# A change to a kernel

A Trainium2 kernel in raw Bass. Each change is traced through the code before it is run; then its result is given, and at the end why.

## The inputs

From the reference program:

~~~python
kernel_name = 'mk_xattn_ffn_d4_seqx_r4_a3c9ac'
~~~

The reference program's inputs, by name, type and shape:

~~~text
x: float32 [1, 2048, 256]
ctx_768: float32 [1, 1601, 192]
mask_BxS2_bf1: bool [1, 1601]
L0_xattn_Wq: float32 [256, 256]
L0_xattn_bq: float32 [256]
L0_xattn_Wkv: float32 [512, 192]
L0_xattn_bkv: float32 [512]
L0_xattn_Wo: float32 [256, 256]
L0_xattn_bo: float32 [256]
L0_ffn_gate_weight: float32 [16, 256]
L0_ffn_expert_up: float32 [16, 256, 128]
L0_ffn_expert_down: float32 [16, 128, 256]
L0_ffn_shared_up: float32 [256, 512]
L0_ffn_shared_down: float32 [512, 256]
L1_xattn_wq: float32 [256, 256]
L1_xattn_bq: float32 [256]
L1_xattn_wk: float32 [192, 256]
L1_xattn_bk: float32 [256]
L1_xattn_wv: float32 [192, 256]
L1_xattn_bv: float32 [256]
L1_xattn_wo: float32 [256, 256]
L1_xattn_bo: float32 [256]
L1_ffn_router_w: float32 [8, 256]
L1_ffn_w1: float32 [8, 1024, 256]
L1_ffn_b1: float32 [8, 1024]
L1_ffn_w2: float32 [8, 256, 1024]
L1_ffn_b2: float32 [8, 256]
L2_xattn_Wq: float32 [256, 256]
L2_xattn_bq: float32 [256]
L2_xattn_Wk: float32 [256, 192]
L2_xattn_bk: float32 [256]
L2_xattn_Wv: float32 [256, 192]
L2_xattn_bv: float32 [256]
L2_xattn_Wo: float32 [256, 256]
L2_xattn_bo: float32 [256]
L2_ffn_Wg: float32 [256, 8]
L2_ffn_bg: float32 [8]
L2_ffn_We: float32 [8, 256, 256]
L2_ffn_be: float32 [8, 256]
L3_xattn_Wq: float32 [256, 256]
L3_xattn_Wk: float32 [192, 256]
L3_xattn_Wv: float32 [192, 256]
L3_xattn_Wo: float32 [256, 256]
L3_ffn_router_w: float32 [256, 16]
L3_ffn_router_b: float32 [16]
L3_ffn_w_gate: float32 [16, 256, 352]
L3_ffn_w_up: float32 [16, 256, 352]
L3_ffn_w_down: float32 [16, 352, 256]
L3_ffn_sw_gate: float32 [256, 352]
L3_ffn_sw_up: float32 [256, 352]
L3_ffn_sw_down: float32 [352, 256]
~~~

## The kernel

This version passes the check below. Parts that the changes do not touch are left out, as marked.

~~~python
import concourse.bass as bass
from concourse import mybir
from contextlib import ExitStack
T, D, S, DC = 2048, 256, 1601, 192
P = 128
NT = T // P
Q = 512
NQ = T // Q
TPQ = Q // P
NK = (S + P - 1) // P
KREM = S - (NK - 1) * P
NG = 4
# ... lines 13 to 23 left out
ATT = [dict(dh=16, pw=32, hpg=4, nsub=1), dict(dh=16, pw=32, hpg=4, nsub=1),
       dict(dh=32, pw=64, hpg=2, nsub=2), dict(dh=16, pw=32, hpg=4, nsub=1)]
# ... lines 26 to 30 left out
class Count:
    def __init__(self, sem, n=0):
        self.sem, self.n, self.it, self.per, self.first = sem, n, None, 0, 0
    def loop(self, it, first, per):
        self.it, self.first, self.per, self.start = it, first, per, self.n
    def end(self, trips):
        assert self.n - self.start == self.per, (self.sem, self.n - self.start, self.per)
        self.n, self.it = self.start + trips * self.per, None
    def step(self, more=1):
        self.n += more
    def at(self, back=0):
        v = self.n - back
        assert v > 0, self.sem
        return v if self.it is None or self.per == 0 else (self.it - self.first) * self.per + v
def chunk_of(n, parts):
    return [n * i // parts for i in range(parts + 1)]
def side_schedule(g, hpg, first, last):
    units = hpg * TPQ
    nxt1 = not (last and g == NG - 1)
    nxt2 = not (last and g >= NG - 2)
    half = units * 3 // 8
    late = [("max", (g + 1) % NG, u, c) for u in range(half, units) for c in range(4)] if nxt1 else []
    early = [("max", (g + 2) % NG, u, c) for u in range(half) for c in range(4)] if nxt2 else []
    jobs = late + early[:6] + ([("turn", (g + 1) % NG)] if nxt1 else []) + early[6:]
# ... lines 55 to 66 stand in the diff
def side_prologue(hpg):
    units = hpg * TPQ
    return max_jobs(0, hpg, 0, units) + [("turn", 0)] + max_jobs(1, hpg, 0, units * 3 // 8)
def projection_order(L, part):
    keys, values = [("key", u) for u in range(8)], [("value", v) for v in range(NK)]
    if L == 0:
        return keys[0:4] if part == 0 else [x for pair in zip(keys[4:8], values[0:4]) for x in pair] + values[4:]
    if L == 2:
        return keys if part == 0 else values
    return [x for pair in zip(keys, values[0:8]) for x in pair] + values[8:] if part == 0 else []
class Staging:
    def __init__(self, counts, landed):
        self.counts, self.landed = counts, landed
        self.last, self.n = [None, None], 0
    def take(self, kind):
        buf, before = self.n % 2, self.last[self.n % 2]
        self.n += 1
        self.counts[kind].step()
        self.landed[kind][buf].step(16)
        self.last[buf] = (self.counts[kind].sem, self.counts[kind].n,
                          self.landed[kind][buf].sem, self.landed[kind][buf].n)
        return buf, before
def build(nc, A, out):
    f32, bf16, u8 = mybir.dt.float32, mybir.dt.bfloat16, mybir.dt.uint8
    u32, i32 = mybir.dt.uint32, mybir.dt.int32
    ALU, ACT, AX = mybir.AluOpType, mybir.ActivationFunctionType, mybir.AxisListType
    q_parts = nc.dram_tensor("q_parts", [3, D, T], bf16, kind="Internal").ap()
# ... lines 94 to 99 stand in the diff
        def sb(name, shape, dt=f32, stack=ctx):
            return stack.enter_context(nc.sbuf_tensor(name, shape, dt))
        def sem(name):
            return ctx.enter_context(nc.semaphore(name))
# ... lines 104 to 107 left out
        ident = sb("ident", [P, P])
# ... lines 109 to 112 left out
        const_rows = sb("const_rows", [65, 4 * Q], bf16)
# ... lines 114 to 132 left out
        WO = sb("wo", [P, NG // 2, D])
        BO = sb("bo", [P, D])
        first = ExitStack()
        with first:
            mask_row_u8 = sb("mask_row_u8", [1, S], u8, first)
        att = ExitStack()
# ... lines 139 to 145 stand in the diff
            V = sb("v", [P, NK, 512], f32, att)
            QS = [sb(f"q_stack{i}", [100, 4, Q], bf16, att) for i in range(4)]
            MX4 = [sb(f"mx4_{i}", [P, 16, 4], f32, att) for i in range(2)]
            MX = [sb(f"mx{i}", [P, 16], f32, att) for i in range(2)]
            MN = sb("m_neg", [16, P], f32, att)
            MR = sb("m_rest", [16, P], f32, att)
            MP = sb("m_part", [16, 4, P], bf16, att)
            QK = [sb(f"qk{i}", [P, Q], f32, att) for i in range(2)]
            QP = [sb(f"qk_part{i}", [P, 3, Q], bf16, att) for i in range(2)]
            XNC = sb("xn_chunk", [P, TPQ, D], f32, att)
# ... lines 156 to 162 stand in the diff
        tab, rows_tab = ExitStack(), ExitStack()
        small, dense, routing, all_l1 = ExitStack(), ExitStack(), ExitStack(), ExitStack()
        def routing_buffers(tag, stack):
# ... lines 166 to 172 left out
        with tab:
# ... lines 174 to 177 left out
            with small:
                WUS = [sb(f"w_up_s{i}", [P, 1024], f32, small) for i in range(2)]
                silu_ffn = ExitStack()
                with silu_ffn:
                    WDS = [sb(f"w_down_s{i}", [P, 1, D], f32, silu_ffn) for i in range(2)]
                    HTS = [sb(f"h_t_s{i}", [P, 1, Q], f32, silu_ffn) for i in range(2)]
# ... lines 184 to 223 left out
        PS = ctx.enter_context(nc.psum_tensor("ps", [P, 8, 512], f32))
# ... lines 225 to 256 left out
        s_ks = [sem(f"s_ks{g}") for g in range(NG)]
        s_kt = [sem(f"s_kt{g}") for g in range(NG)]
# ... lines 259 to 261 left out
        s_sc = sem("s_sc")
        s_pr = sem("s_pr")
# ... lines 264 to 270 stand in the diff
        s_mx = sem("s_mx")
        s_mp = sem("s_mp")
# ... lines 273 to 310 left out
        def ones_of(L, odd):
            dh, pw, hpg = ATT[L]["dh"], ATT[L]["pw"], ATT[L]["hpg"]
            at = dh - odd
            return V[:].rearrange("p k (g e j w) -> p (k g) e j w", e=2, j=hpg, w=pw)[:, :, odd, :, at:at + 1]
        def key_rows(k):
            return P if k < NK - 1 else KREM
        def load_keys(eng, L, g):
            dh, nsub, hpg = ATT[L]["dh"], ATT[L]["nsub"], ATT[L]["hpg"]
            done = s_kt[g] if L in (1, 3) else s_ks[g]
            for i, (part, _) in enumerate(PRODUCTS):
                src = k_parts[part].rearrange("(h d) s -> d h s", d=dh)[:, g * hpg:(g + 1) * hpg, :]
                r, sub = (i, 0) if nsub == 1 else (i % 3, i // 3)
                eng.dma_start(KS[r * dh:(r + 1) * dh, 4 * g + sub:4 * g + 4:nsub, :], src).then_inc(done, 16)
        @block.sync
        def _(sp):
            fences = [0]
            wpad = Count(s_wpad)
            kp, qp = Count(s_kp), Count(s_qp)
            kd, qd = [Count(s) for s in s_kd], [Count(s) for s in s_qd]
# ... lines 330 to 335 stand in the diff
                a = ATT[L]
                dh, pw, hpg = a["dh"], a["pw"], a["hpg"]
                H = D // dh
# ... lines 339 to 342 left out
                if L < 3:
                    keys.append((WK1[DC - P:DC - P + 1, :], A[f"bk{L}"].rearrange("(a n) -> a n", a=1)))
                for dst, src in keys:
                    sp.dma_start(dst, src).then_inc(s_wk, 16)
                loads = [(WQ[:], A[f"wq{L}"].rearrange("(k p) n -> p k n", p=P)),
                         (WV0[:], A[f"wv{L}"][0:P, :]), (WV1[0:DC - P, :], A[f"wv{L}"][P:DC, :])]
                loads.append((WO[:], A[f"wo{L}"].rearrange("(a p) n -> p a n", p=P)))
                if L < 3:
                    loads += [(BQ[:], A[f"bq{L}"].rearrange("(m p) -> p m", p=P)),
                              (WV1[DC - P:DC - P + 1, :], A[f"bv{L}"].rearrange("(a n) -> a n", a=1)),
                              (BO[:], A[f"bo{L}"].partition_broadcast(P))]
                for dst, src in loads:
                    sp.dma_start(dst, src, allow_slow_non_contiguous=True).then_inc(s_wa, 16)
            def load_constant_rows(L):
# ... lines 357 to 360 left out
                for row, src in rows:
                    sp.dma_start(KS[row:row + 1, :, :], src.unsqueeze(1).to_broadcast([1, 16, S]))\
                      .then_inc(s_ksc, 16)
            def store_key_parts(u):
# ... lines 365 to 368 left out
                n = min(Q, S - c * Q)
                dst = k_parts[:, m * P:(m + 1) * P, c * Q:c * Q + n].rearrange("r p t -> p r t")
                sp.dma_start(dst, QP[buf][:, :, 0:n]).then_inc(s_kd[buf], 16)
                kd[buf].step(16)
            def store_query_parts(c, m):
# ... lines 374 to 376 left out
                dst = q_parts[:, m * P:(m + 1) * P, c * Q:(c + 1) * Q].rearrange("r p t -> p r t")
# ... lines 378 to 383 left out
            def load_queries(L, t, buf):
                a = ATT[L]
                dh, hpg = a["dh"], a["hpg"]
                c, g = (t, 0) if isinstance(t, int) else t
                cols = bass.ts(c, Q)
                dst = QS[buf]
                if a["nsub"] == 1:
                    for row, (_, part) in enumerate(PRODUCTS):
                        src = q_parts[part].rearrange("(h d) t -> d h t", d=dh)[:, g * hpg:(g + 1) * hpg, cols]
                        sp.dma_start(dst[row * dh:(row + 1) * dh, :, :], src).then_inc(s_ql[buf], 16)
                else:
                    for row, (_, part) in enumerate(PRODUCTS):
                        src = q_parts[part].rearrange("(h d) t -> d h t", d=dh)[:, g * hpg:(g + 1) * hpg, cols]
# ... lines 397 to 402 stand in the diff
                mp.step()
                sp.wait_ge(s_mp, mp.at())
# ... lines 405 to 409 left out
                src = m_parts[:, 0:units * P].rearrange("r (j x) -> r j x", x=Q)
                sp.dma_start(QS[g][96:100, 0:4:a["nsub"], :], src).then_inc(s_mr, 16)
# ... lines 412 to 416 left out
            for c in range(1, NQ):
# ... lines 418 to 423 left out
            for L in range(4):
# ... lines 425 to 427 left out
                if L >= 2:
                    sp.dma_start(GB[:, L, 0:E], A[f"gb{L}"].partition_broadcast(P)).then_inc(s_gl, 16)
# ... lines 430 to 433 left out
            wait_landed(kd)
            load_keys(sp, 0, 0)
# ... lines 436 to 441 stand in the diff
                load_queries(L, (0, 1), 1)
                store_query_parts(0, 1)
# ... lines 444 to 452 left out
                for d in range(1, NQ):
# ... lines 454 to 457 left out
                pairs = NK * a["hpg"] // 2
                def iteration(it, first, last):
                    for g in range(NG):
                        if not (first and g == 0):
                            pv.step(pairs)
                        if not (last and g > 0):
                            if not (first and g == 0):
                                sp.wait_ge(s_pv, pv.at())
# ... lines 466 to 471 stand in the diff
                for it in range(1, NQ - 1):
# ... lines 473 to 478 stand in the diff
                if L < 3:
                    load_attention_weights(L + 1)
# ... lines 481 to 489 left out
                    def at(name):
                        return A[name][bass.ds(e, 1)].rearrange("a p x -> (a p) x")
# ... lines 492 to 602 left out
            sp.wait_ge(s_out, 16 * NQ)
        @block.gpsimd
        def _(pool):
# ... lines 606 to 619 left out
            def link(ins):
                n[0] += 1
                ins.then_inc(s_const, 1)
                pool.wait_ge(s_const, n[0])
# ... lines 624 to 662 left out
            for L in range(4):
# ... lines 664 to 681 left out
                if L < 3:
                    wa.step(16 * 7)
                    pool.wait_ge(s_wa, wa.at())
                    pool.wait_ge(s_xn, NQ * L + L + 1)
# ... lines 686 to 705 left out
                if L in (1, 3):
                    pool.dma_start(x_place.rearrange("(a p) d -> p a d", p=P),
                                   zeros[:].unsqueeze(1).to_broadcast([P, PLACES // P, D])).then_inc(s_z, 16)
# ... lines 709 to 720 left out
                if L in (1, 3):
# ... lines 722 to 731 left out
                    if L == 1:
                        for e in range(EARLY):
                            pool.wait_ge(s_we[e], 32)
                            pool.sem_inc(s_wr, 1)
# ... lines 736 to 743 left out
                        for e in range(EARLY, 8):
                            pool.wait_ge(s_we[e], 32)
                            pool.sem_inc(s_wr, 1)
# ... lines 747 to 766 left out
        def _(act):
            act.sem_inc(s_hr, HR_FREE)
            act.sem_inc(s_yf, YF_FREE)
            act.sem_inc(s_y, Y_FREE)
            fences = [0]
            stat_c, xt, xtc = Count(s_stat), Count(s_xt), Count(s_xtc)
            kj, qj, bq = Count(s_kj), Count(s_qj), Count(s_bq)
# ... lines 774 to 780 stand in the diff
            fence(act, fences)
            def root():
# ... lines 783 to 785 left out
            def copy_turned(chunks, bank):
                for c in chunks:
                    xt.step()
                    act.wait_ge(s_xt, xt.at())
                    for half in range(2):
                        act.activation(xnT[:, half, c * Q:(c + 1) * Q], PS[:, bank + 2 * (c % 2) + half, :],
                                       ACT.Copy).then_inc(s_xtc, 1)
            def take(kind):
                buf, before = staged.take(kind)
# ... lines 795 to 798 left out
            def copy_keys(u):
                n = min(Q, S - u % 4 * Q)
# ... lines 801 to 803 left out
                act.activation(QK[buf][:, 0:n], PS[:, u % 2, 0:n], ACT.Copy)
                act.activation(QP[buf][:, 0, 0:n], PS[:, u % 2, 0:n], ACT.Copy).then_inc(s_kc, 1)
            def copy_values(L, v):
                dh, pw = ATT[L]["dh"], ATT[L]["pw"]
# ... lines 808 to 812 left out
                r, hpg = key_rows(v), ATT[L]["hpg"]
# ... lines 814 to 827 left out
            for L in range(4):
                a = ATT[L]
                dh, pw, hpg, nsub = a["dh"], a["pw"], a["hpg"], a["nsub"]
# ... lines 831 to 836 left out
                act.activation(BQS[:], BQ[:], ACT.Copy, scale=scale).then_inc(s_bq, 1)
# ... lines 838 to 850 left out
                for d in range(1, NQ):
                    xt.step()
                    act.wait_ge(s_xt, xt.at())
                    for half in range(2):
                        act.activation(xnT[:, half, d * Q:(d + 1) * Q], PS[:, half, :], ACT.Copy).then_inc(s_xtc, 1)
# ... lines 856 to 862 left out
                pair = [0]
                def exps(k):
                    r = key_rows(k)
                    bias = mask_col if L == 3 else None
                    for j in range(npair):
                        b = pair[0] % 2
                        sc.step()
                        act.wait_ge(s_sc, sc.at())
                        if pv.n > 3:
                            act.wait_ge(s_pv, pv.at(3))
                        pv.step()
                        act.activation(PR[pair[0] % 4][0:r, :, :], PS[0:r, 2 * b:2 * b + 2, :], ACT.Exp,
                                       bias=mask_col[0:r, k:k + 1] if L == 3 else zero_col[0:r, :],
                                       scale=1.0).then_inc(s_pr, 1)
                        pair[0] += 1
                def copy_sums(g):
                    o.step(NK * npair)
                    act.wait_ge(s_pv, o.at())
                    if ot.n > 1:
# ... lines 882 to 911 stand in the diff
                E, ft = f["E"], f["ft"]
                PB = (routing_small if L in (0, 2) else routing_large)["prob"]
                combT = combT_small if L == 2 else combT_l1
                root()
                copy_turned(range(NQ), 0)
# ... lines 917 to 921 left out
                if L in (1, 2):
                    for c in range(NQ):
                        ctc.step()
                        act.wait_ge(s_ct, ctc.at())
                        act.activation(combT[:, c * Q:(c + 1) * Q], PS[0:8, c % 2, :], ACT.Copy).then_inc(s_ctc, 1)
                if L == 2:
                    dn.step(4 * NT)
                elif L == 1:
# ... lines 930 to 945 left out
                else:
                    job = [0]
                    def expert(par):
                        for c in range(NQ):
                            for t, rows in enumerate(ft):
# ... lines 951 to 958 left out
                                else:
                                    if t == 0:
                                        if dn.n > TPQ:
                                            act.wait_ge(s_y, dn.at(TPQ))
# ... lines 963 to 980 left out
                    else:
                        def routed(par):
                            tr.step()
                            act.wait_ge(s_tr, tr.at())
                            act.activation(XT[par][:], PS[:, 6:8, 0:CAP], ACT.Copy).then_inc(s_te, 1)
# ... lines 986 to 1005 left out
        def _(dve):
# ... lines 1007 to 1014 left out
            os_ = Count(s_os)
            lg, ex = Count(s_lg), Count(s_ex)
# ... lines 1017 to 1023 stand in the diff
            def link(ins):
                ins.then_inc(s_v, 1)
                v.step()
                dve.wait_ge(s_v, v.at())
            def masks():
                dve.wait_ge(s_mask, 3 * 16)
                link(dve.memset(mask_col[:], 0.0))
                for r, lo, hi in ((P, 0, NK - 1), (KREM, NK - 1, NK)):
                    link(dve.tensor_copy(mask_col[0:r, lo:hi], mask_u8[0:r, lo:hi]))
                    link(dve.tensor_scalar(mask_col[0:r, lo:hi], mask_col[0:r, lo:hi], 1.0, -MASKED,
                                           ALU.subtract, ALU.mult))
                link(dve.tensor_scalar(mask_row, mask_row_u8[:], 1.0, -MASKED, ALU.subtract, ALU.mult))
            def statistics():
# ... lines 1037 to 1039 left out
                dve.tensor_scalar(mv[:, :, 1], mv[:, :, 1], EPS, None, ALU.add).then_inc(s_stat, 1)
                std.step()
                dve.wait_ge(s_std, std.at())
                link(dve.reciprocal(rstd[:], rstd[:]))
            def statistics_ahead():
                statistics()
                dve.sem_inc(s_rs, 1)
            def normalized(c, into):
                for i in range(TPQ):
                    t = c * TPQ + i
                    last = dve.tensor_scalar(into[i], X[:, t, :], mv[:, t, 0:1], rstd[:, t:t + 1],
                                             ALU.subtract, ALU.mult)
# ... lines 1052 to 1080 left out
            for L in range(4):
                a = ATT[L]
                dh, pw, hpg, nsub = a["dh"], a["pw"], a["hpg"], a["nsub"]
# ... lines 1084 to 1101 left out
                scale = 0.25 if dh == 16 else 32.0 ** -0.5
                njob = [0]
                nd = TPQ * hpg
                def side(job, it):
                    bank = 5 + njob[0] % 3
                    njob[0] += 1
                    sj.step()
                    if job[0] == "turn":
                        if md.n > 0:
                            dve.wait_ge(s_md, md.at())
                        md.step(16)
                    dve.wait_ge(s_sj, sj.at())
                    if job[0] == "max":
                        _, g, u, c = job
                        ins = dve.reduce_max(MX4[g % 2][:, u, c:c + 1], PS[:, bank, 0:CK[c]], AX.X)
                        ins.then_inc(s_sf, 1)
                        if u == units - 1 and c == 3:
                            dve.wait_ge(s_sf, sf.at())
                            dve.reduce_max(MX[g % 2][:, 0:units], MX4[g % 2][:, 0:units, :], AX.X).then_inc(s_mx, 1)
                    elif job[0] == "turn":
                        neg, rest = MN[0:units, :], MR[0:units, :]
                        dve.tensor_scalar(neg, PS[0:units, bank, 0:P], -1.0, None, ALU.mult).then_inc(s_sf, 1)
                        dve.wait_ge(s_sf, sf.at())
                        link(dve.tensor_copy(MP[0:units, 1, :], neg))
# ... lines 1126 to 1153 stand in the diff
                        side(job, it)
                sides(side_prologue(hpg), 0)
                def iteration(it, first, last):
# ... lines 1157 to 1162 stand in the diff
                                    dve.wait_ge(s_sf, sf.at())
                                dve.bn_stats(stat[:, k, :], X[:, k, :])
                iteration(0, True, False)
                if L < 3:
                    dve.wait_ge(s_bo, L + 1)
                for it in range(1, NQ - 1):
# ... lines 1169 to 1175 stand in the diff
                link(last)
                fence(dve, fences)
                f = FFN[L]
# ... lines 1179 to 1191 left out
                def wide(z, n=E):
                    return z[:].unsqueeze(2).to_broadcast([P, NT, n])
                def rank(z, out_, n):
# ... lines 1195 to 1199 left out
                    dve.tensor_copy(back, count_up[:, 0:n].unsqueeze(1).to_broadcast([P, NT, n]))
                    c, last = later_greater(1)
                    link(last)
                    for d in range(1, n):
# ... lines 1204 to 1206 left out
                        dve.tensor_tensor(out_[:, :, 0:n - d], out_[:, :, 0:n - d], now, ALU.add)
# ... lines 1208 to 1258 left out
                if L in (0, 2):
                    dve.tensor_tensor(cb, pb, wide(R1), ALU.mult).then_inc(s_cb, 1)
                else:
                    link(dve.tensor_tensor(pb, pb, wide(R1), ALU.mult))
                    link(dve.memset(TOT[:, 0, :], 0.0))
                    dve.sem_inc(s_cb, 1)
# ... lines 1265 to 1299 left out
                    dve.sem_inc(s_cb, 1)
                    dve.sem_inc(s_ix, 1)
                    ix.step()
                if L == 1:
# ... lines 1304 to 1315 left out
                    dve.sem_inc(s_ti, 1)
                if L in (1, 2):
                    for t in range(NT):
                        by.step()
                        dve.wait_ge(s_by, by.at())
                        dve.tensor_tensor(X[:, t, :], X[:, t, :], PS[:, 4 + t % 4, 0:D], ALU.add).then_inc(s_yf, 1)
                        yf.step()
                def fetched(L):
                    buf = YG1 if L == 1 else [q[:] for q in YG]
                    for t in range(NT):
                        for r in range(2):
# ... lines 1327 to 1332 left out
                            dve.scalar_tensor_tensor(X[:, t, :], buf[k % 4], WR[r][:, t:t + 1], X[:, t, :],
                                                     ALU.mult, ALU.add).then_inc(s_ix, 1)
# ... lines 1335 to 1337 left out
                def add_tile(t, e):
# ... lines 1339 to 1349 left out
                    dve.scalar_tensor_tensor(X[:, t, :], PS[:, b, 0:D], c, X[:, t, :], ALU.mult, ALU.add).then_inc(s_yf, 1)
                nyt = [0]
                hjob = [0]
                def expert(e, last=False):
                    for c in range(NQ + 1):
                        if c < NQ and f["gated"]:
                            for t, rows in enumerate(ft):
# ... lines 1357 to 1360 left out
                                if t == 0:
                                    if dn.n > TPQ:
                                        dve.wait_ge(s_y, dn.at(TPQ))
# ... lines 1364 to 1366 left out
                                dve.tensor_tensor(HT[c % 2][0:rows, t, :], SG[p][0:rows, :],
                                                  PS[0:rows, 2 * p + 1, :], ALU.mult).then_inc(s_hr, 1)
# ... lines 1369 to 1375 left out
                if L == 2:
                    dn.step(4 * NT)
                    for i in range(4):
                        for t in range(NT):
                            y.step()
                            dve.wait_ge(s_y, y.at())
                            for k in range(2):
                                dve.wait_ge(s_yf, yf.at())
                                yf.step()
                                dve.scalar_tensor_tensor(
                                    X[:, t, :], PS[:, t % 8, k * D:(k + 1) * D],
                                    comb[:, t, i * 2 + k:i * 2 + k + 1], X[:, t, :],
                                    ALU.mult, ALU.add).then_inc(s_yf, 1)
# ... lines 1389 to 1435 left out
                else:
# ... lines 1437 to 1450 left out
                    else:
# ... lines 1452 to 1461 left out
                        def products(par):
                            for t, rows in enumerate(ft):
# ... lines 1464 to 1469 left out
                                dve.tensor_tensor(HT[par][0:rows, t, 0:CAP], SG[p][0:rows, 0:CAP],
                                                  PS[0:rows, 2 * p + 1, 0:CAP], ALU.mult).then_inc(s_hr, 1)
# ... lines 1472 to 1487 left out
        def _(pe):
            fences = [0]
            mm = pe.matmul
            xn, xtc, wa, wk = Count(s_xn), Count(s_xtc), Count(s_wa), Count(s_wk)
# ... lines 1492 to 1498 stand in the diff
            uc, ge = Count(s_uc), Count(s_ge)
            fence(pe, fences)
            def turn_chunk(bank, tile):
# ... lines 1502 to 1504 left out
                for half in range(2):
                    for i in range(TPQ):
                        last = pe.transpose(PS[:, bank + half, i * P:(i + 1) * P],
                                            tile(i)[:, half * P:(half + 1) * P], ident[:])
                last.then_inc(s_xt, 1)
            def turn_tokens(logits):
                start = xtc.n
                for c in range(NQ):
# ... lines 1513 to 1519 left out
                logits(NQ - 1).then_inc(s_lg, 1)
            def project_key_half(u, fresh, k):
                m, c = u // 4, u % 4
                n = min(Q, S - c * Q)
                o, cols = PS[:, u % 2, 0:n], slice(m * P, (m + 1) * P)
                if k == 0:
# ... lines 1526 to 1528 left out
                    mm(o, WK0[:, cols], C0[:, c * Q:c * Q + n], start=True, stop=False)
                else:
                    mm(o, WK1[:, cols], C1[:, c * Q:c * Q + n], start=False, stop=True).then_inc(s_kj, 1)
# ... lines 1532 to 1554 left out
            for L in range(4):
                a = ATT[L]
                dh, pw, hpg, nsub = a["dh"], a["pw"], a["hpg"], a["nsub"]
# ... lines 1558 to 1562 left out
                def project_query(bank, c, m):
                    cols = slice(m * P, (m + 1) * P)
                    mm(PS[:, bank, :], WQ[:, 0, cols], xnT[:, 0, c * Q:(c + 1) * Q], start=True, stop=False)
                    return mm(PS[:, bank, :], WQ[:, 1, cols], xnT[:, 1, c * Q:(c + 1) * Q], start=False, stop=True)
# ... lines 1567 to 1575 left out
                for g in range(NG):
# ... lines 1577 to 1579 left out
                njob, pair, used = [0], [0], [0]
                def slot_of(j):
                    return j * nsub
                def side(job):
                    bank = 5 + njob[0] % 3
# ... lines 1585 to 1589 left out
                            pe.wait_ge(s_ql[g], ql[g].at())
                            pe.wait_ge(ks[g].sem, ks[g].at())
# ... lines 1592 to 1606 stand in the diff
                    elif not fresh:
                        if sf.n > 2:
                            pe.wait_ge(s_sf, sf.at(2))
                    sf.step()
                    if job[0] == "max":
                        _, g, u, c = job
                        j, qt = u // TPQ, u % TPQ
                        last = mm(PS[:, bank, 0:CK[c]], QS[g][0:97, slot_of(j), qt * P:(qt + 1) * P],
# ... lines 1615 to 1627 stand in the diff
                            last = mm(PS[:, bank, 0:D], OT[:, a, i * P:(i + 1) * P], WO[:, a, :],
                                      start=a == 0, stop=a == NG // 2 - 1)
                    last.then_inc(s_sj, 1)
                def scores(g, k, j, i):
                    r = key_rows(k)
                    b = 2 * (pair[0] % 2)
                    if i == 0:
                        if pr.n > 1:
                            pe.wait_ge(s_pr, pr.at(1))
                        pr.step()
                    jj = 2 * j + i
                    for sub in range(nsub):
                        rows = 100 if sub == 0 else 96
                        last = mm(PS[0:r, b + i, :], KS[0:rows, (g * hpg + jj) * nsub + sub, k * P:k * P + r],
                                  QS[g][0:rows, slot_of(jj) + sub, :], start=sub == 0, stop=sub == nsub - 1)
                    if i == 1:
                        pair[0] += 1
                        last.then_inc(s_sc, 1)
                def weigh(g, k):
                    r = key_rows(k)
                    for j in range(npair):
                        use.step()
                        pe.wait_ge(s_pr, use.at())
                        for i in range(2):
                            jj = 2 * j + i
                            last = mm(PS[pw * jj:pw * jj + pw, 4, :],
                                      V[0:r, k, (g * hpg + jj) * pw:(g * hpg + jj) * pw + pw],
# ... lines 1655 to 1657 left out
                        last.then_inc(s_pv, 1)
# ... lines 1659 to 1690 left out
                for n, job in enumerate(jobs):
                    side(job)
                    if n % every == every - 1 and behind:
                        kind, u = behind.pop(0)
# ... lines 1695 to 1704 left out
                def iteration(first, last):
                    njob[0] = 0
                    for g in range(NG):
# ... lines 1708 to 1711 left out
                        for k, slot in enumerate(side_schedule(g, hpg, first, last)):
                            for job in slot[:2]:
                                side(job)
                            cut = [2 + n for n in chunk_of(max(len(slot) - 2, 0), 2 * npair)]
                            for j in range(npair):
                                for i in range(2):
                                    scores(g, k, j, i)
                                    for job in slot[cut[2 * j + i]:cut[2 * j + i + 1]]:
                                        side(job)
                            if k == 0 and not (first and g == 0):
                                weigh((g - 1) % NG, NK - 1)
                            elif k > 0:
                                if k == 1 and not (first and g == 0):
                                    cs.step()
                                    pe.wait_ge(s_os, cs.at())
                                weigh(g, k - 1)
                iteration(True, False)
                for it in range(1, NQ - 1):
                    iteration(False, False)
# ... lines 1731 to 1738 stand in the diff
                E, ft = f["E"], f["ft"]
                gl.step({0: 6 * 16, 1: 32, 2: 16, 3: 0}[L])
                combT = combT_small if L == 2 else combT_l1
# ... lines 1742 to 1767 left out
                if L in (1, 2):
                    for c in range(NQ):
# ... lines 1770 to 2013 left out
        a[f"wo{L}"] = pairs_of_groups(a[f"wo{L}"], ATT[L]["hpg"])
# ... lines 2015 to 2042 left out
~~~

## The check

Each version is built for the chip and then run in the instruction-level simulator with its race detector on. The run must end, and the outputs must be finite and agree with the reference within bounds. A version can fail by a data race, a semaphore race, a deadlock, NaN or inf, wrong values, a read of memory that it has not written, or a refusal by the build. The simulator fills memory that was never written with NaN and refuses most reads of bytes that still belong to an earlier tile.

## Change 1, to the kernel above

~~~diff
--- before.py
+++ after.py
@@ -55,12 +55,9 @@
     spread = NK if nxt2 else NK - 3
     cut = chunk_of(len(jobs), spread) + [len(jobs)] * (NK - spread)
     slots = [jobs[cut[k]:cut[k + 1]] for k in range(NK)]
-    if not (first and g == 0):
-        slots[2].append(("den", (g - 1) % NG))
-        slots[5].append(("spread", (g - 1) % NG))
-        if g == 0:
-            for i in range(TPQ):
-                slots[6 + i].append(("out", i))
+    if g == 0 and not first:
+        for i in range(TPQ):
+            slots[8 + i].append(("out", i))
     return slots
 def max_jobs(g, hpg, lo, hi):
     return [("max", g, u, c) for u in range(lo, hi) for c in range(4)]
@@ -94,6 +91,8 @@
     k_parts = nc.dram_tensor("k_parts", [3, D, S], bf16, kind="Internal").ap()
     x_place = nc.dram_tensor("x_place", [PLACES, D], f32, kind="Internal").ap()
     y_place = nc.dram_tensor("y_place", [PLACES, D], f32, kind="Internal").ap()
+    row_sums = nc.dram_tensor("row_sums", [2, 4, 512], f32, kind="Internal").ap()
+    row_recips = nc.dram_tensor("row_recips", [2, 32, 64], f32, kind="Internal").ap()
     m_parts = nc.dram_tensor("m_parts", [4, NG * TPQ * P], bf16, kind="Internal").ap()
     ctx = ExitStack()
     with ctx:
@@ -139,7 +138,7 @@
         with att:
             PR = [sb(f"probs{i}", [P, 2, Q], f32, att) for i in range(4)]
             OS = [sb(f"o_sum{i}", [P, Q], f32, att) for i in range(2)]
-            RD = sb("recip", [P, 16], f32, att)
+            DEN = [sb(f"row_sum{i}", [32, 64], f32, att) for i in range(2)]
             RDX = [sb(f"recip_wide{i}", [P, Q], f32, att) for i in range(2)]
             OT = sb("o_t", [P, NG // 2, Q], f32, att)
             KS = sb("k_stack", [100, 16, S], bf16, att)
@@ -156,7 +155,7 @@
             XNQ = [XNC[:]] + [PR[d][:].rearrange("p a (b n) -> p (a b) n", n=D) for d in range(1, NQ)]
         ln2 = ExitStack()
         with ln2:
-            sb("skip_sums", [P, 4 * 2 * Q + 2 * Q + 16 + 2 * Q + NG // 2 * Q + Q], f32, ln2)
+            sb("skip_sums", [P, 4 * 2 * Q + 2 * Q + 2 * 64 + 2 * Q + NG // 2 * Q + Q], f32, ln2)
             sb("skip_keys", [100, 16, S], bf16, ln2)
             sb("skip_values", [P, NK, 512], f32, ln2)
             XN = sb("xn", [P, NT, D], f32, ln2)
@@ -264,7 +263,9 @@
         s_pv = sem("s_pv")
         s_os = sem("s_os")
         s_ot = sem("s_ot")
+        s_dn = sem("s_dn")
         s_rd = sem("s_rd")
+        s_ri = sem("s_ri")
         s_rx = sem("s_rx")
         s_sj = sem("s_sj")
         s_sf = sem("s_sf")
@@ -330,6 +331,7 @@
             staged = Staging({"key": Count(s_kp), "query": Count(s_qp)},
                              {"key": [Count(s) for s in s_kd], "query": [Count(s) for s in s_qd]})
             mp, md, pv = Count(s_mp), Count(s_md), Count(s_pv)
+            os_, dn, rd, ri = Count(s_os), Count(s_dn), Count(s_rd), Count(s_ri)
             wf = Count(s_y, Y_FREE)
             px, yc, tr = Count(s_px), Count(s_yc), Count(s_tr)
             def load_attention_weights(L):
@@ -397,6 +399,27 @@
                         r = row % 3
                         sp.dma_start(dst[r * dh:(r + 1) * dh, row // 3::2, :], src).then_inc(s_ql[buf], 16)
                 sp.dma_start(dst[96:97, :, :], ones_row).then_inc(s_ql[buf], 16)
+            def move_row_sums():
+                g = (os_.n - 1) % NG
+                at = dh - g % 2
+                sp.wait_ge(s_os, os_.at())
+                dn.step(16)
+                sp.dma_start(row_sums[g % 2, 0:hpg, :], OS[g % 2][at:P:pw, :]).then_inc(s_dn, 16)
+                sp.wait_ge(s_dn, dn.at())
+                dn.step(16)
+                src = row_sums[g % 2, 0:hpg, :].rearrange("j (b x) -> (j b) x", x=64)
+                sp.dma_start(DEN[g % 2][0:8 * hpg, :], src).then_inc(s_dn, 16)
+            def spread_reciprocals():
+                g = (os_.n - 1) % NG
+                rd.step()
+                sp.wait_ge(s_rd, rd.at())
+                ri.step(16)
+                sp.dma_start(row_recips[g % 2, 0:8 * hpg, :], DEN[g % 2][0:8 * hpg, :]).then_inc(s_ri, 16)
+                sp.wait_ge(s_ri, ri.at())
+                for j in range(hpg):
+                    at = j * pw + g % 2 * dh
+                    src = row_recips[g % 2, 8 * j:8 * j + 8, :].rearrange("b x -> (b x)").partition_broadcast(dh)
+                    sp.dma_start(RDX[g % 2][at:at + dh, :], src).then_inc(s_rx, 16)
             def store_max_rows(L, g):
                 a = ATT[L]
                 units = a["hpg"] * TPQ
@@ -436,6 +459,7 @@
             load_keys(sp, 0, 1)
             for L in range(4):
                 a = ATT[L]
+                dh, pw, hpg = a["dh"], a["pw"], a["hpg"]
                 store_query_parts(0, 0)
                 wait_landed(qd)
                 load_queries(L, (0, 0), 0)
@@ -466,6 +490,10 @@
                             if first:
                                 wait_landed(qd)
                             load_queries(L, (it, 3) if g == 0 else (it + 1, g - 1), (g + 3) % 4)
+                        if not (first and g == 0):
+                            os_.step()
+                            move_row_sums()
+                            spread_reciprocals()
                         if not (last and g == NG - 1):
                             store_max_rows(L, (g + 1) % NG)
                 iteration(0, True, False)
@@ -473,6 +501,9 @@
                     iteration(it, False, False)
                 iteration(NQ - 1, False, True)
                 pv.step(pairs)
+                os_.step()
+                move_row_sums()
+                spread_reciprocals()
                 fence(sp, fences)
                 f = FFN[L]
                 E = f["E"]
@@ -774,7 +805,7 @@
             staged = Staging({"key": Count(s_kp), "query": Count(s_qp)},
                              {"key": [Count(s) for s in s_kd], "query": [Count(s) for s in s_qd]})
             vj, vm = Count(s_vj), Count(s_vm)
-            sc, pv, o, ot, rd, dv = Count(s_sc), Count(s_pv), Count(s_pv), Count(s_ot), Count(s_rd), Count(s_ot)
+            sc, pv, o, ot = Count(s_sc), Count(s_pv), Count(s_pv), Count(s_ot)
             lc, ctc = Count(s_lc), Count(s_ct)
             h, dn, hr = Count(s_h), Count(s_y, Y_FREE), Count(s_hr, HR_FREE)
             tr, ut = Count(s_tr), Count(s_ut)
@@ -882,30 +913,17 @@
                         act.wait_ge(s_ot, ot.at(1))
                     ot.step()
                     act.activation(OS[g % 2][:], PS[:, 4, :], ACT.Copy).then_inc(s_os, 1)
-                def widen_reciprocals(g):
-                    at = g % 2 * dh
-                    rd.step()
-                    act.wait_ge(s_rd, rd.at())
-                    if dv.n > 0:
-                        act.wait_ge(s_ot, dv.at(0))
-                    dv.step()
-                    act.activation(RDX[g % 2][:].rearrange("p (a w) -> p a w", w=pw)[:, :, at:at + dh],
-                                   RD[:, 0:TPQ * hpg].unsqueeze(2).to_broadcast([P, TPQ * hpg, dh]),
-                                   ACT.Copy).then_inc(s_rx, 1)
                 def iteration(first):
                     for g in range(NG):
                         for k in range(NK):
                             exps(k)
                             if k == 0 and not (first and g == 0):
                                 copy_sums((g - 1) % NG)
-                            if k == 3 and not (first and g == 0):
-                                widen_reciprocals((g - 1) % NG)
                 iteration(True)
                 for it in range(1, NQ - 1):
                     iteration(False)
                 iteration(False)
                 copy_sums(NG - 1)
-                widen_reciprocals(NG - 1)
                 act.activation(warm[:], zero_col[:], ACT.Sqrt)
                 fence(act, fences)
                 f = FFN[L]
@@ -1017,7 +1035,7 @@
             gl = Count(s_gl)
             by = Count(s_by)
             h, sg, dn, y, yf = Count(s_h), Count(s_sg), Count(s_y, Y_FREE), Count(s_y, Y_FREE), Count(s_yf, YF_FREE)
-            sf, rx = Count(s_sf), Count(s_rx)
+            sf, rx, rs_in = Count(s_sf), Count(s_rx), Count(s_dn)
             yd = [Count(q) for q in s_yd]
             ix, yg = Count(s_ix), [Count(q) for q in s_yg]
             up, tr = Count(s_up), Count(s_tr)
@@ -1126,28 +1144,24 @@
                         link(dve.tensor_tensor(rest, neg, MP[0:units, 1, :], ALU.subtract))
                         link(dve.tensor_copy(MP[0:units, 2, :], rest))
                         dve.tensor_tensor(MP[0:units, 3, :], rest, MP[0:units, 2, :], ALU.subtract).then_inc(s_mp, 1)
-                    elif job[0] == "den":
-                        g = job[1]
-                        if rx.n > 0:
-                            dve.wait_ge(s_rx, rx.at(0))
-                        rx.step()
-                        sums = PS[:, bank, :].rearrange("p (a w) -> p a w", w=pw)[:, :, dh - g % 2]
-                        dve.reciprocal(RD[:, 0:nd], sums).then_inc(s_sf, 1)
-                        dve.wait_ge(s_sf, sf.at())
-                        dve.sem_inc(s_rd, 1)
-                    elif job[0] == "spread":
-                        g = job[1]
-                        pair = OT[:, g // 2, :]
-                        into = pair if g % 2 == 0 else OS[1][:]
-                        dve.tensor_tensor(into, OS[g % 2][:], PS[:, bank, :], ALU.mult).then_inc(s_sf, 1)
-                        dve.wait_ge(s_sf, sf.at())
-                        if g % 2 == 1:
-                            link(dve.tensor_tensor(pair, pair, OS[1][:], ALU.add))
-                        dve.sem_inc(s_ot, 1)
                     else:
                         t = (it - 1) * TPQ + job[1]
                         x = X[:, bass.ds(t, 1), :].rearrange("p a d -> p (a d)") if not isinstance(t, int) else X[:, t, :]
                         dve.tensor_tensor(x, x, PS[:, bank, 0:D], ALU.add).then_inc(s_sf, 1)
+                def invert_row_sums(g):
+                    rs_in.step(32)
+                    dve.wait_ge(s_dn, rs_in.at())
+                    sums = DEN[g % 2][0:8 * hpg, :]
+                    dve.reciprocal(sums, sums).then_inc(s_rd, 1)
+                def divide_sums(g):
+                    rx.step(16 * hpg)
+                    dve.wait_ge(s_rx, rx.at())
+                    pair = OT[:, g // 2, :]
+                    if g % 2 == 0:
+                        dve.tensor_tensor(pair, OS[0][:], RDX[0][:], ALU.mult).then_inc(s_ot, 1)
+                    else:
+                        link(dve.tensor_tensor(OS[1][:], OS[1][:], RDX[1][:], ALU.mult))
+                        dve.tensor_tensor(pair, pair, OS[1][:], ALU.add).then_inc(s_ot, 1)
                 def sides(jobs, it):
                     for job in jobs:
                         sf.step()
@@ -1157,6 +1171,11 @@
                     njob[0] = 0
                     for g in range(NG):
                         for k, slot in enumerate(side_schedule(g, hpg, first, last)):
+                            if not (first and g == 0):
+                                if k == 4:
+                                    invert_row_sums((g - 1) % NG)
+                                if k == 7:
+                                    divide_sums((g - 1) % NG)
                             sides(slot, it)
                             if last and g == NG - 1 and k < NT - TPQ:
                                 if k == 0:
@@ -1169,7 +1188,9 @@
                     iteration(it, False, False)
                 iteration(NQ - 1, False, True)
                 njob[0] = 0
-                sides([("den", NG - 1), ("spread", NG - 1)] + [("out", i) for i in range(TPQ)], NQ)
+                invert_row_sums(NG - 1)
+                divide_sums(NG - 1)
+                sides([("out", i) for i in range(TPQ)], NQ)
                 dve.wait_ge(s_sf, sf.at())
                 for t in range(NT - TPQ, NT):
                     last = dve.bn_stats(stat[:, t, :], X[:, t, :])
@@ -1492,7 +1513,7 @@
             kc, vc, qc, qe, xp = Count(s_kc), Count(s_vc), Count(s_qc), Count(s_qe), Count(s_xp)
             ksc, ql, mr = Count(s_ksc), [Count(s) for s in s_ql], Count(s_mr)
             ks_queues = [[Count(s) for s in s_ks], [Count(s) for s in s_kt]]
-            pr, use, cs, rx, os_, ot, sf, mx = Count(s_pr), Count(s_pr), Count(s_os), Count(s_rx), Count(s_os), Count(s_ot), Count(s_sf), Count(s_mx)
+            pr, use, cs, ot, sf, mx = Count(s_pr), Count(s_pr), Count(s_os), Count(s_ot), Count(s_sf), Count(s_mx)
             gl, cb, ctc, yf = Count(s_gl), Count(s_cb), Count(s_ctc), Count(s_yf, YF_FREE)
             w, hr = [Count(s) for s in s_w], Count(s_hr, HR_FREE)
             xe, te, yc = [Count(q) for q in s_xe], Count(s_te), Count(s_yc)
@@ -1592,15 +1613,9 @@
                     elif job[0] == "turn":
                         mx.step()
                         pe.wait_ge(s_mx, mx.at())
-                    elif job[0] == "den":
-                        os_.step()
-                        pe.wait_ge(s_os, os_.at())
-                    elif job[0] == "spread":
-                        rx.step()
-                        pe.wait_ge(s_rx, rx.at())
                     elif job[0] == "out" and job[1] == 0:
-                        if ot.n > 0:
-                            pe.wait_ge(s_ot, ot.at())
+                        ot.step(NG)
+                        pe.wait_ge(s_ot, ot.at())
                     if njob[0] == 1:
                         if sf.n > 0:
                             pe.wait_ge(s_sf, sf.at(0))
@@ -1615,13 +1630,6 @@
                                   KS[0:97, (g * hpg + j) * nsub, CKO[c]:CKO[c] + CK[c]], start=True, stop=True)
                     elif job[0] == "turn":
                         last = pe.transpose(PS[0:units, bank, 0:P], MX[job[1] % 2][:, 0:units], ident[:])
-                    elif job[0] == "den":
-                        for i in range(TPQ):
-                            last = pe.transpose(PS[:, bank, i * P:(i + 1) * P], OS[job[1] % 2][:, i * P:(i + 1) * P], ident[:])
-                    elif job[0] == "spread":
-                        for i in range(TPQ):
-                            last = pe.transpose(PS[:, bank, i * P:(i + 1) * P], RDX[job[1] % 2][:, i * P:(i + 1) * P], ident[:])
-                        ot.step()
                     else:
                         i = job[1]
                         for a in range(NG // 2):
@@ -1731,8 +1739,8 @@
                 iteration(False, True)
                 weigh(NG - 1, NK - 1)
                 njob[0] = 0
-                for job in [("den", NG - 1), ("spread", NG - 1)] + [("out", i) for i in range(TPQ)]:
-                    side(job)
+                for i in range(TPQ):
+                    side(("out", i))
                 cs.step()
                 fence(pe, fences)
                 f = FFN[L]
~~~

### Trace

1. Hunks in diff order.
- `side_schedule`: "den" and "spread" jobs go; "out" moves from slots 6..9 to 8..11.
- DRAM: `row_sums` [2,4,512] and `row_recips` [2,32,64] are added.
- SBUF: `RD` becomes `DEN[2]` [32,64]; `skip_sums` follows with 2*64.
- Semaphores `s_dn`, `s_ri` are added.
- sync: counters, `move_row_sums`, `spread_reciprocals`, `dh, pw, hpg` set per layer, calls once per group and once at the tail.
- ACT: `widen_reciprocals` and its counters go.
- DVE: `invert_row_sums` at k=4, `divide_sums` at k=7, and both at the tail.
- PE: "den" and "spread" go; "out" steps `ot` by NG.

2. Shapes and rows. In L0, dh=16, pw=32, hpg=4. `ones_of` puts the ones column at `dh - odd`, so the sums are in PSUM rows 16,48,80,112 (even g) or 15,47,79,111 (odd g). `OS[g % 2][at:P:pw, :]` takes exactly those, [4,512]. In L2, dh=32, pw=64, hpg=2: rows 32,96 or 31,95, [2,512]. The partition step is in dim 0, where the Trainium skill "DMA: Bandwidth & Descriptors" says a DMA takes its partitions. The reload "(j b) x" with x=64 gives 8*hpg rows: 32 or 16, within DEN's 32.

3. Broadcast back. Head j is rows 8j..8j+7 of `row_recips`, 512 contiguous values, sent to `RDX[at:at+dh]` with `at = j*pw + g%2*dh`. These are the value rows of head j in group parity g%2 (L0 odd: 16..31, 48..63, and so on). The source repeats, the destination names each element once.

4. Does anyone write the other rows of RDX? The DMAs cover half the partitions, and `dve.tensor_tensor(pair, OS[0][:], RDX[0][:], ...)` reads all 128. The zero fill is not in the printed lines. The old ACT write covered only columns `at:at+dh` of each pw, and the old PE transposes read all of RDX[g%2]; DVE then added both parities. The passing code therefore needed zeros in the complementary columns. Whether that fill spans the full tile is in left-out lines (a column-only fill would be an odd form); the verdict does not rest on a guess of its absence. Its order before the new DMA: the sync queue waits on `s_os` and `s_rd`, so it inherits what ACT and DVE had waited for by then.

5. `s_dn` counts. Group 1: store +16, sync waits 16, load +16, DVE waits 32. Group 2: sync waits 48, DVE 64. Can group 2's store feed DVE's wait for 32? Sync issues it only after `sp.wait_ge(s_rd, rd.at())` for group 1, and `s_rd` rises from a reciprocal behind the wait for 32. It cannot.

6. `s_rx` counts. Four DMAs give 64 a group in L0, and `rx.step(16 * hpg)` waits for all 64; in L2 32. The next group's broadcasts follow the next `s_rd`, raised behind `divide_sums`' wait. Only full totals are waited for. `s_ri` is 16 per group and waited at once.

7. Reuse of buffers. DEN[g%2] is read by the `row_recips` store, waited through `s_ri` before sync loads anything two groups later. `row_recips[g%2]` is rewritten two groups later, after an `s_rd` that follows DVE's wait on `s_rx` for this group. RDX[g%2]: `divide_sums(g)` reads it, and the next invert's `s_rd` comes from a later DVE instruction. The Trainium skill "TensorE: Matmul & The Clock Gate" calls the DVE queue strict FIFO, and `link` waits on later instructions and the `s_sf` traffic come between as well. No writer overtakes a reader.

8. OS. ACT copy number n (from 0) waits `ot.at(1)` = n-1, so groups 0..n-2 are divided. For n=2 that is `s_ot` ≥ 1, raised by the last read of OS[0]. The row-sum DMA of that group finished before `s_dn`, before the divide. The odd in-place multiply follows the DMA the same way and is linked before the add.

9. Same-engine read of `pair`. The even divide raises only `s_ot` and DVE does not wait for it. Does the odd add see stale data? The skill on VectorE warns that DRAIN is no fence. Between them lie many DVE instructions and, right before, `link(dve.tensor_tensor(OS[1][:], ...))`, whose completion wait covers an instruction later in the FIFO. The earlier write is done; suspicion closed.

10. OT and PE. At it=1, g=0: k=4 inverts group 3, k=7 divides it, `s_ot`=4. PE's first "out" in slot 8 has `ot.step(NG)`, waits 4. Middle trip it=2 waits 8, it=3 waits 12, tail 16; L1 begins from 16 on ACT, PE and DVE alike. The next OT write is group 0's divide at g=1, k=7, after DVE took all four "out" jobs through `s_sj`. OT is not overwritten while PE reads it.

11. Banks and `s_sf`. Both engines drop the same jobs, and both take `5 + njob % 3`. Each remaining job raises `s_sf` once; PE waits `sf.at(2)`, or all at the first job after a reset. The tail resets `njob` on both and runs four "out" jobs. Slot 11 is below NK=13.

12. Deadlock. In group g sync waits `s_pv` for the previous group's last weigh (PE k=0), loads queries, then waits `s_os` (ACT k=0). None needs DVE past k=4. DVE at k=4 may stall PE's side banks, but sync then only needs its DMAs. DVE raises `s_rd`, sync broadcasts, DVE passes k=7. `store_max_rows` waits for the "turn": with 65 jobs in 13 slots it has index 46, slot 9; in the short schedule 41 jobs in 10 slots give slot 9 too. It lies after k=7, matching sync's order. At the tail ACT's `copy_sums(NG - 1)` raises the 16th `s_os`; sync, DVE and PE follow in a line. No cycle.

13. Group numbers in sync: `os_` steps 15 times inside the iterations and once at the tail, 16 per layer, so `(os_.n - 1) % NG` starts at 0 in each layer. `dh, pw, hpg` are bound in the layer loop of the enclosing function before any call.

14. Space and operands. DEN takes 2*256 B against 64 B for RD: +448 B per partition, mirrored in `skip_sums` (128 for 16 floats), so XN keeps its place relative to the attention tiles. The full total cannot be formed. All DVE operands start at partition 0, in one quadrant; DMAs touch SBUF and DRAM only. Sums for real tokens are finite exponentials, taken fp32 to fp32.

15. Weighing. No fault was found. The riskiest new access is the full-tile read of RDX in `divide_sums`, half of whose rows come from an unprinted fill; the data rows close on `dve.wait_ge(s_rx, rx.at())`. A lesser risk is the strided-partition DMA source. The forecast is a pass.

Verdict before the run: it passes the check (chance of passing: 82 in 100).

### Result

The version passed the check. It also gave the right result on a Trainium2 chip.

## Why change 1 passed

A near version deadlocked:

~~~text
DeadlockException: Deadlock detected!
simulate(): machine quiescent with 64 timeline(s) still parked — deadlock:
  core 0 I-12413: parked on SemWait { wait: SyncWait { sync_type: semaphore, id: 153, ant_name: Some("s_dn"), wait_mode: sem_ge_imm, wait_value: Some(864), wait_reg: None }, receive_overhead_ns: 7 }
  core 0 I-2414: parked on SemWait { wait: SyncWait { sync_type: semaphore, id: 100, ant_name: Some("s_fence"), wait_mode: sem_ge_imm, wait_value: Some(20), wait_reg: None }, receive_overhead_ns: 35 }
[cut]
~~~

From that version to this one:

~~~diff
--- before.py
+++ after.py
@@ -1036,5 +1036,5 @@
             by = Count(s_by)
             h, sg, dn, y, yf = Count(s_h), Count(s_sg), Count(s_y, Y_FREE), Count(s_y, Y_FREE), Count(s_yf, YF_FREE)
-            sf, rx, dn = Count(s_sf), Count(s_rx), Count(s_dn)
+            sf, rx, rs_in = Count(s_sf), Count(s_rx), Count(s_dn)
             yd = [Count(q) for q in s_yd]
             ix, yg = Count(s_ix), [Count(q) for q in s_yg]
@@ -1150,6 +1150,6 @@
                         dve.tensor_tensor(x, x, PS[:, bank, 0:D], ALU.add).then_inc(s_sf, 1)
                 def invert_row_sums(g):
-                    dn.step(32)
-                    dve.wait_ge(s_dn, dn.at())
+                    rs_in.step(32)
+                    dve.wait_ge(s_dn, rs_in.at())
                     sums = DEN[g % 2][0:8 * hpg, :]
                     dve.reciprocal(sums, sums).then_inc(s_rd, 1)
~~~

The easiest place to break was the DVE counter for `s_dn`. On that engine `dn` already means `Count(s_y, Y_FREE)`, and the FFN code uses it: `dve.wait_ge(s_y, dn.at(TPQ))` and, in layer 2, `dn.step(4 * NT)`. This version keeps a name of its own: `rs_in = Count(s_dn)`, with `rs_in.step(32)` and `dve.wait_ge(s_dn, rs_in.at())`. Each group's two DMAs from `move_row_sums` raise `s_dn` by 32, so the wait always equals what sync delivers.

The near version rebound `dn` to `Count(s_dn)` on the line right after the one that makes the `s_y` counter. The message shows a wait for `s_dn` ≥ 864. It is not sync's: that queue waits at 16, 48, 80 and so on, which leave 16 modulo 32, while 864 is 27 × 32. It is therefore DVE's. Layer 0 delivers 16 × 32 = 512. Likely this is layer 1's first inversion, wanting 512 + 320 + 32, where 320 would be FFN steps on the shared object (those lines are left out). Sync would stop at 544, since `spread_reciprocals` waits on `s_rd`, raised only behind DVE's wait. The rule, from the code: a `Count` must step only for increments of its own semaphore.

The chip run passed too.

The trace in hindsight. Step 5 decided the case, with the 32-per-group count and sync's wait on `s_rd` between groups; steps 6 to 8, 10 and 12 close the other handshakes. The trace did not ask whether the new DVE counter could collide with the existing `dn`; it counted the waits correctly, but the near version fails exactly on that name. Step 4 left the zero fill of RDX open because its lines are not printed, and step 14 could not form the full space total. The result settles both: the build fits and the full-tile read yields right values. It also settles the strided-partition source doubted in step 15.

To carry over. When a change adds a semaphore counter inside a long engine function, search that whole function for an existing counter of the same name, and check that every `step` on the object matches increments of its own semaphore, in later phases and layers too.
